# A change to a kernel

A Trainium2 kernel in Tile. Each change is traced through the code before it is run; then its result is given, and at the end why.

## The inputs

From the reference program:

~~~python
kernel_name = 'mk_adj_preln_d4_adj_128_3b6f30'
~~~

The reference program's inputs, by name, type and shape:

~~~text
x: float32 [32, 512, 128]
adj: float32 [512, 512]
L0_gnn_W: float32 [128, 128]
L0_gnn_b: float32 [128]
L1_gnn_w3_w: float32 [128, 256]
L1_gnn_w3_b: float32 [128]
L1_gnn_u3_w: float32 [128, 128]
L1_gnn_u3_b: float32 [128]
L1_gnn_w4_w: float32 [128, 256]
L1_gnn_w4_b: float32 [128]
L1_gnn_w5_w: float32 [128, 256]
L1_gnn_w5_b: float32 [128]
L1_gnn_u5_w: float32 [128, 128]
L1_gnn_u5_b: float32 [128]
L2_gnn_W: float32 [128, 128]
L2_gnn_a_src: float32 [128, 1]
L2_gnn_a_dst: float32 [128, 1]
L3_gnn_w: float32 [128, 128]
L3_gnn_a_src: float32 [128]
L3_gnn_a_dst: float32 [128]
~~~

## The kernel

This version passes the check below. Parts that the changes do not touch are left out, as marked.

~~~python
import heapq
import math
from contextlib import ExitStack
import concourse.bass as bass
import concourse.tile as tile
from concourse import mybir
# ... lines 7 to 13 stand in the diff
EPS = 1e-5
STEPS = 5
SLOPE = 0.2
W = 32
Q = P // W
# ... lines 19 to 30 stand in the diff
class Op:
    def __init__(self, engine, cost, due, emit, delay):
        self.engine, self.cost, self.due, self.emit, self.delay = engine, cost, due, emit, delay
        self.id, self.waits, self.then, self.vals = None, 0, [], []
class Plan:
    DELAY = {"PE": 0.24, "ACT": 0.15, "DVE": 0.12, "POOL": 0.1, "SP": 2.4, "AQ": 2.4}
# ... lines 37 to 42 left out
    def op(self, engine, cost, due, emit, r=(), w=(), delay=None):
        o = Op(engine, cost, due, emit, self.DELAY[engine] if delay is None else delay)
        o.id = len(self.ops)
        before = {}
        for items, writes in ((r, False), (w, True)):
            for item in items:
                v, parts = item if isinstance(item, tuple) else (item, None)
                parts = range(len(v.writers)) if parts is None else [parts]
                if v not in o.vals:
                    o.vals.append(v)
                    v.uses += 1
                for c in parts:
                    before.update((p.id, p) for p in v.writers[c])
                    if writes:
                        before.update((p.id, p) for p in v.readers[c])
        for items, writes in ((r, False), (w, True)):
            for item in items:
                v, parts = item if isinstance(item, tuple) else (item, None)
                for c in range(len(v.writers)) if parts is None else [parts]:
                    if writes:
                        v.writers[c], v.readers[c] = [o], []
                    else:
                        v.readers[c].append(o)
        before.pop(o.id, None)
        for p in before.values():
# ... lines 68 to 74 stand in the diff
            o.tail = o.cost + o.delay + max((q.tail for q in o.then), default=0)
            o.first, o.after = o.waits, len(o.then)
            for q in o.then:
                self.before[q].append(o)
        self.uses = {v: v.uses for o in self.ops for v in o.vals}
        best = math.inf, None
        for last, hurry in self.ends:
            for again in range(6):
                if again:
                    late = self.put_off()
                for o in self.ops:
                    if not again:
                        o.soon = min(o.due, last - o.tail * hurry)
                    else:
                        o.soon = late[o] / self.SLOT if o.at > self.near_end else o.due
                self.attempt()
                if self.end < best[0]:
                    best = self.end, [o.soon for o in self.ops]
# ... lines 93 to 95 left out
        for o, soon in zip(self.ops, best[1]):
# ... lines 97 to 100 left out
    def put_off(self):
        ready = {e: [] for e in self.DELAY}
        busy = dict.fromkeys(self.DELAY, False)
        events, late, now, count = [], {}, 0.0, 0
# ... lines 105 to 108 left out
        while True:
# ... lines 110 to 117 left out
            now, _, kind, o = heapq.heappop(events)
# ... lines 119 to 127 left out
    def attempt(self):
# ... lines 129 to 132 left out
        for o in self.ops:
            o.waits = o.first
        free = {k: list(reversed(v)) for k, v in self.buffers.items()}
# ... lines 136 to 141 left out
        now, count, work, look, left = 0.0, 0, [], 0.0, sum(o.engine == "PE" for o in self.ops)
# ... lines 143 to 146 left out
        def start(e):
# ... lines 148 to 150 left out
            kept = []
# ... lines 152 to 173 left out
        def keep_going():
# ... lines 175 to 193 left out
            post(now + self.IDLE, 1, o)
        def settle(o, same):
            for q in o.then:
                if (q.engine == o.engine == "PE") == same:
                    q.waits -= 1
                    if not q.waits:
                        heapq.heappush(ready[q.engine], (q.soon, q.id))
        for e in ready:
            start(e)
        while events:
            now, _, kind, o = heapq.heappop(events)
            if kind == 2:
                pass
            elif kind == 0:
                busy[o.engine] = False
                settle(o, True)
            else:
                done += o.id is not None
                settle(o, False)
                for v in o.vals:
# ... lines 214 to 219 stand in the diff
        return self.end
@with_exitstack
def gnn_stack(ctx: ExitStack, tc: tile.TileContext, a: dict, out: bass.AP):
    nc = tc.nc
    x, adj = a["x"], a["adj"]
    B, N, D = x.shape
    C = N // P
    sb = ctx.enter_context(tc.tile_pool(name="sb", bufs=1))
    psum = ctx.enter_context(tc.tile_pool(name="psum", bufs=1, space=bass.MemoryType.PSUM))
    dram = ctx.enter_context(tc.tile_pool(name="dram", bufs=1, space=bass.MemoryType.DRAM))
    serial = iter(range(10000))
    def tiles(n, shape, name, pool=sb, dtype=F32):
        return [pool.tile(shape, dtype, name=f"{name}_{next(serial)}") for _ in range(n)]
    def flat(t):
        return t.rearrange("p c k -> p (c k)")
    TOKENS, SMALL = [P, C, D], [P, C]
# ... lines 236 to 251 stand in the diff
        "hv": tiles(2, TOKENS, "hv"),
        "gT": tiles(2, [P, Q, W * C], "gT"),
        "h_gat": tiles(3, [P, C, D + 3], "h_gat"),
# ... lines 255 to 273 stand in the diff
        v.t = tiles(1, shape, name, dtype=dtype)[0]
        return v
# ... lines 276 to 286 stand in the diff
    op("POOL", 0.8, -1000, lambda: make_identity(nc, ident.t), w=[ident])
    op("POOL", 0.1, -999, lambda: nc.gpsimd.memset(mhalf.t, -0.5), w=[mhalf])
    op("DVE", 0.1, -1000, lambda: nc.vector.memset(warm.t[:, 0, :], 0.0), w=[warm])
    op("ACT", 1.4, -1000, lambda: nc.scalar.activation(warm.t[:, 1, :1], warm.t[:, 0, :1], AF.Tanh), r=[warm])
    run_up = Val("bank")
# ... lines 292 to 294 left out
    op("PE", 0.43 * RUN_UP, -1002, turn_nothing, r=[warm], w=[run_up])
    xs = []
    for b in range(B):
        v = Val("x", C)
        op("SP", 0.5, -1002 if b == 0 else max(-995 + b, STEPS * b - 20) if b >= 8 else -995 + b,
           lambda v=v, b=b: nc.sync.dma_start(v.t, x[b].rearrange("(c p) d -> p c d", p=P)), w=[v], delay=(3.75, 5.2, 4.5, 5)[b] if b < 4 else 3)
        xs.append(v)
    adj_sb = Val("e", C)
    for c in range(C):
# ... lines 304 to 316 stand in the diff
    for l, w in ((2, "L2_gnn_W"), (3, "L3_gnn_w")):
        w_aug[l] = fixed([P, D + 3], f"w_aug{l}", 2)
        op("SP", 0.45, -990.5, lambda l=l, w=w: nc.sync.dma_start(w_aug[l].t[:, :D], a[w]), w=[w_aug[l][0]], delay=5)
        a_pair[l] = fixed([P, 2], f"a_pair{l}", 2)
        for i, k in enumerate(("src", "dst")):
# ... lines 322 to 327 stand in the diff
        p = Val("bank")
        turned.append(p)
        def turn_adj(c=c, p=p):
            for m in range(C):
                nc.tensor.transpose(p.t[:, m, :], adj_sb.t[:, c, m * P:(m + 1) * P], ident.t)
        op("PE", C * TURN, -800, turn_adj, r=[adj_sb[c], ident], w=[p])
        op("ACT", A, -800, lambda c=c, p=p: nc.scalar.copy(adjT.t[:, :, c * P:(c + 1) * P], p.t), r=[p], w=[adjT[c]])
        if c % 2 == 0:
            junk = Val("r")
            op("ACT", 0.7, -801, lambda c=c, junk=junk: nc.scalar.activation(
                flat(junk.t), adj_sb.t[:, c, :], AF.Copy, accum_out=deg.t[:, c:c + 1]), r=[adj_sb[c]], w=[junk, deg[c]])
    def block(t, m):
        return t[:, m, m * P:(m + 1) * P]
    diag = Val("v", C)
# ... lines 342 to 364 stand in the diff
    op("ACT", 0.25, -900, lambda: nc.scalar.mul(minus.t, ident.t, -1.0), r=[ident], w=[minus])
    def transposed(dues, *group, then=()):
        dues = dues if isinstance(dues, tuple) else (dues,) * len(group)
        due = dues[-1]
        p = Val("bank", len(group))
        t = fixed([P, len(group), P], "wT")
# ... lines 371 to 377 stand in the diff
            op("ACT", 0.1 + 0.12 * plain, due, lambda: nc.scalar.copy(t.t[:, :plain, :], p.t[:, :plain, :]), r=[p], w=[t])
        for i in range(plain, len(group)):
            op("ACT", 0.25, due, lambda i=i: nc.scalar.mul(t.t[:, i, :], p.t[:, i, :], group[i][1]), r=[p], w=[t])
        return t
    def halves(k, sign=ident):
        return [(raw[k], at, sign) for at in (0, D)]
    def one(v):
        return [(v, 0, ident)]
    w0T = transposed(-11.7, (one(w0), 1), then=turned)
    gates = transposed((-700, -9.5, -700, -15.8), (halves("w4"), 1), (one(raw["u3"]), 1), (halves("w3") + halves("w4", minus), 1), (halves("w5"), 1), then=turned)
    u5T = transposed(-15.2, (one(raw["u5"]), 0.5), then=turned)
    gats = transposed(-0.4, (one(w_aug[2]), 1), (one(w_aug[3]), 1))
    gate_b = {}
    for k, u, half in (("w4", "u3", True), ("w3", "u3", True), ("w5", "u5", False)):
        gate_b[k] = fixed([P, 1], "gate_b" + k)
        op("DVE", 0.1, -14, lambda k=k, u=u: nc.vector.tensor_add(gate_b[k].t, raw["b" + k].t, raw["b" + u].t),
           r=[raw["b" + k], raw["b" + u]], w=[gate_b[k]])
        if half:
            op("DVE", 0.1, -14, lambda k=k: nc.vector.tensor_scalar_mul(gate_b[k].t, gate_b[k].t, 0.5), w=[gate_b[k]])
    for i, l in enumerate((2, 3)):
        p = Val("bank")
        op("PE", 0.3, 9, lambda i=i, l=l, p=p: nc.tensor.matmul(p.t[:, 0, :2], gats.t[:, i, :], a_pair[l].t, start=True, stop=True),
           r=[gats, a_pair[l]], w=[p])
# ... lines 401 to 414 left out
    def norm_relu(b, y, due, times=None):
        xb, off, rstd = xs[b], Val("off"), Val("rstd")
        mv, ve = norm_stats(b, due)
        op("POOL", 1.0, due, lambda: nc.gpsimd.tensor_tensor(rstd.t, ve.t, mhalf.t, ALU.pow), r=[ve, mhalf], w=[rstd])
        if times:
            op("DVE", 0.1, due, lambda: nc.vector.tensor_mul(rstd.t, rstd.t, times.t), r=[times], w=[rstd])
        op("DVE", 0.1, due, lambda: nc.vector.scalar_tensor_tensor(off.t, mv.t[:, :, 0], -1.0, rstd.t, op0=ALU.mult, op1=ALU.mult),
           r=[mv, rstd], w=[off])
        for c in range(C):
            op("ACT", 0.385, due, lambda c=c: nc.scalar.activation(
                chunk(y, c), xb.t[:, c, :], AF.Relu, bias=off.t[:, c:c + 1], scale=rstd.t[:, c:c + 1]),
               r=[xb[c], off, rstd], w=[y[c * len(y.writers) // C]])
    def norm_first(b, y):
        xb, off, f = xs[b], Val("off", C), Val("rstd", C)
        mv, ve = norm_stats(b, -802)
        for parts in ((0, 2, 1), (3,)):
# ... lines 431 to 436 left out
            op("POOL", 1.0, -802, lambda some=some: nc.gpsimd.tensor_tensor(
                f.t[:, some], f.t[:, some], mhalf.t[:, some], ALU.pow), r=[mhalf], w=fs)
            op("DVE", 0.1, -801.5, lambda some=some: nc.vector.scalar_tensor_tensor(
                off.t[:, some], mv.t[:, some, 0], -1.0, f.t[:, some], op0=ALU.mult, op1=ALU.mult), r=[mv, *fs], w=offs)
        op("DVE", 0.2, -800.5, lambda: nc.vector.tensor_scalar(
            y.t[:, 0, :], xb.t[:, 0, :], mv.t[:, 0, 0:1], 0.0, op0=ALU.subtract, op1=ALU.max), r=[xb[0], mv], w=[y[0]])
        op("DVE", 0.2, -802, lambda: nc.vector.tensor_scalar_mul(y.t[:, 0, :], y.t[:, 0, :], f.t[:, 0:1]), r=[f[0]], w=[y[0]])
# ... lines 444 to 446 left out
        op("DVE", 0.1, -801, lambda: nc.vector.tensor_scalar_add(dinv.t, deg.t, 1.0), r=[deg], w=[dinv])
        op("POOL", 1.0, -801, lambda: nc.gpsimd.tensor_tensor(dinv.t, dinv.t, mhalf.t, ALU.pow), r=[mhalf], w=[dinv])
    def center_relu(b, y, due):
        xb, st, mv, off, ve, rstd = xs[b], Val("st", C), Val("mv", 2), Val("off", 2), Val("ve"), Val("rstd")
# ... lines 451 to 458 left out
            op("DVE", 0.22, due, aggr, r=[st[2 * a], st[2 * a + 1]], w=[mv[a], off[a]])
            for c in (2 * a, 2 * a + 1):
                op("ACT", 0.385, due, lambda c=c: nc.scalar.activation(
                    y.t[:, c, :], xb.t[:, c, :], AF.Relu, bias=off.t[:, c:c + 1]), r=[xb[c], off[a]], w=[y[c]])
        op("DVE", 0.1, due, lambda: nc.vector.tensor_scalar_add(ve.t, mv.t[:, :, 1], EPS), r=[mv], w=[ve])
# ... lines 464 to 472 stand in the diff
            for c in range(C):
# ... lines 474 to 507 stand in the diff
        for q in range(Q):
# ... lines 509 to 558 stand in the diff
            def times(c=c):
                row = adjT.t[:, c, :]
                terms = [(0, c, row[:, :c * P]), (c, c + 1, diag.t[:, c, :]), (c + 1, C, row[:, (c + 1) * P:])]
                for lo, hi, right in terms:
                    if lo < hi:
                        nc.tensor.matmul(flat(p.t)[:, lo * P:hi * P], h.t[:, c, :], right, start=c == lo == 0,
                                         stop=c == C - 1, skip_group_check=True)
            op("PE", MM, due, times, r=[h[c], adjT, diag[c]], w=[p, m])
# ... lines 567 to 574 stand in the diff
                nc.tensor.transpose(drow.t[:, c, :], dinv.t[:, c:c + 1].to_broadcast([P, P]), ident.t)
        op("PE", C * TURN, -6.4, turn_dinv, r=[dinv, ident, begun], w=[drow])
        op("DVE", 0.1, -790, lambda: nc.vector.tensor_mul(dinv2.t, dinv.t, dinv.t), r=[dinv], w=[dinv2])
        for m in range(C):
            op("DVE", 0.7, 3.2, lambda m=m: nc.vector.scalar_tensor_tensor(
                anT.t[:, m, :], adjT.t[:, m, :], dinv.t[:, m:m + 1], flat(drow.t), op0=ALU.mult, op1=ALU.mult),
               r=[adjT, dinv, drow], w=[anT[m]])
# ... lines 582 to 593 stand in the diff
                norm_relu(b, y, -797 if b == 1 else due + i, dinv if first else None)
# ... lines 595 to 603 stand in the diff
                for c in range(C):
                    nc.tensor.matmul(p.t[:, c, :], m.t[:, c, :], w0T.t[:, 0, :], start=True, stop=True)
            op("PE", C * MM1, due + i + 3.3, out_mm, r=[m, w0T], w=[p])
            if first:
                for c in range(C):
                    op("DVE", 0.26, due + i - 0.5, lambda b=b, c=c, p=p: nc.vector.scalar_tensor_tensor(
                        xs[b].t[:, c, :], p.t[:, c, :], dinv.t[:, c:c + 1], xs[b].t[:, c, :], op0=ALU.mult, op1=ALU.add),
                       r=[p, dinv], w=[xs[b][c]])
            else:
# ... lines 613 to 640 stand in the diff
            nc.tensor.matmul(flat(gate.t), gates.t[:, 0, :], flat(m.t), start=True, stop=False)
            nc.tensor.matmul(flat(gate.t), gates.t[:, 1, :], flat(hT.t), start=False, stop=True)
        op("PE", 2 * MM, due + 0.2, reset, r=[m, hT, gates], w=[gate])
        op("ACT", A, due - 5, lambda: nc.scalar.activation(flat(r.t), flat(gate.t), AF.Tanh, bias=gate_b["w4"].t, scale=0.5),
           r=[gate, gate_b["w4"]], w=[r])
        op("DVE", V, due - 5, lambda: nc.vector.scalar_tensor_tensor(flat(rh.t), flat(r.t), 1.0, flat(hT.t), op0=ALU.add, op1=ALU.mult),
           r=[r, hT], w=[rh])
        op("PE", MM, due + 0.3, lambda: nc.tensor.matmul(flat(gate.t), gates.t[:, 2, :], flat(m.t), start=False, stop=True,
                                                   skip_group_check=True), r=[m, gates], w=[gate])
        op("ACT", A, due - 5, lambda: nc.scalar.activation(flat(z.t), flat(gate.t), AF.Tanh, bias=gate_b["w3"].t, scale=0.5),
           r=[gate, gate_b["w3"]], w=[z])
        cand, hv, new = Val("bank"), Val("hv"), Val("hT")
        def candidate():
            nc.tensor.matmul(flat(cand.t), gates.t[:, 3, :], flat(m.t), start=True, stop=False)
            nc.tensor.matmul(flat(cand.t), u5T.t[:, 0, :], flat(rh.t), start=False, stop=True)
        op("PE", 2 * MM, due + 0.4, candidate, r=[m, rh, gates, u5T], w=[cand])
        op("ACT", A, due - 5, lambda: nc.scalar.activation(flat(hv.t), flat(cand.t), AF.Tanh, bias=gate_b["w5"].t),
           r=[cand, z, gate_b["w5"]], w=[hv])
        op("DVE", V, due - 5, lambda: nc.vector.tensor_sub(flat(hv.t), flat(hv.t), flat(hT.t)), r=[hT], w=[hv])
        op("DVE", V, due - 5, lambda: nc.vector.scalar_tensor_tensor(flat(hv.t), flat(z.t), 1.0, flat(hv.t), op0=ALU.add, op1=ALU.mult),
           r=[z], w=[hv])
# ... lines 662 to 695 stand in the diff
                op("SP", 0.4, 14 + l, lambda l=l, c=c, far=far: nc.sync.dma_start(
                    maskT[l].t[c * W:(c + 1) * W], far.t[:, :, c, :].rearrange("q i n -> i q n")),
                   r=[far], w=[maskT[l][c]], delay=2.2)
        return maskT
    def gat(b, l, due):
        xb, y, gT, h = xs[b], Val("y", C), Val("gT"), Val("h_gat", 4)
        near = b >= B - NEAR
# ... lines 703 to 712 stand in the diff
            ht = lambda a=a: h.t[:, 2 * a:2 * a + 2]
            def heads(a=a, qt=qt):
                for c in range(2):
                    nc.tensor.matmul(qt()[:, c, :D + 3], gT.t[:, 2 * a + c, :], w_aug[l].t, start=True, stop=True)
            op("PE", 2 * MM1, due + 1.5, heads, r=[gT, w_aug[l]], w=[*qs, h] if a == 0 else [q])
            if near:
                def scores(a=a, qt=qt, ht=ht):
                    for c in range(2):
                        nc.scalar.activation(ht()[:, c, D:D + 3], qt()[:, c, D:D + 3], AF.Exp,
                                             scale=rstd.t[:, 2 * a + c:2 * a + c + 1])
                op("ACT", 0.2, due + 1, scores, r=[q, rstd], w=[h[2 + a]])
                op("DVE", 0.08, due + 1, lambda a=a, ht=ht: nc.vector.tensor_mul(
                    g.t[:, 2 * a:2 * a + 2], ht()[:, :, D], rstd.t[:, 2 * a:2 * a + 2]), r=[rstd, h[2 + a]], w=[g[a]])
                def scale(a=a, qt=qt, ht=ht):
                    for c in range(2):
                        nc.scalar.mul(ht()[:, c, :D], qt()[:, c, :D], g.t[:, 2 * a + c:2 * a + c + 1])
                op("ACT", 2 * 0.385, due + 1.5, scale, r=[q, g[a]], w=[h[a]])
            else:
                op("ACT", 0.1, due + 1, lambda qt=qt, ht=ht: nc.scalar.activation(ht()[:, :, D:D + 3], qt()[:, :, D:D + 3], AF.Exp),
                   r=[q], w=[h[2 + a]])
                op("DVE", 0.335, due + 1.5, lambda qt=qt, ht=ht: nc.vector.tensor_mul(
# ... lines 734 to 747 stand in the diff
                four.t, h.t[:, :, D + 3 - W:]), r=[h], w=[four])
            op("SP", 0.4, due + 1.5, lambda: nc.sync.dma_start(
                line.t, four.t[W - 1::W]), r=[four], w=[line], delay=2.5)
            op("SP", 0.4, due + 1.5, lambda: nc.sync.dma_start(
# ... lines 752 to 759 stand in the diff
        if near:
            def mix_from(js, cs):
                for j in js:
                    for c in cs:
                        nc.tensor.matmul(flat(ps[c // per].t).rearrange("p (c k) -> p c k", c=2)[:, c % per, :D + 1],
                                         e.t[:, j, c * P:(c + 1) * P], h.t[:, j, :D + 1], start=j == 0 and c % per == 0,
                                         stop=j == C - 1, skip_group_check=True)
            for js, cs in [([j], range(C)) for j in range(2 if apart else C)] + [((2, 3), [c]) for c in range(C if apart else 0)]:
                op("PE", len(js) * len(cs) * MM1, due + 4, lambda js=js, cs=cs: mix_from(js, cs),
                   r=[part for j in js for part in (e[j], h[j // 2], h[2 + j // 2])], w=[*ps] if len(js) == 1 else [ps[cs[0]]])
        for a, p in enumerate(ps):
            pt = lambda p=p: flat(p.t).rearrange("p (c k) -> p c k", c=2)
            chunks = range(per * a, per * a + per)
            some = slice(chunks[0], chunks[-1] + 1)
            for c in range(2 if not near else 0):
                def mix(a=a, c=c, pt=pt):
                    i = 2 * a + c
                    for j in range(C):
                        nc.tensor.matmul(pt()[:, c, :D + 1], e.t[:, j, i * P:(i + 1) * P], h.t[:, j, :D + 1],
# ... lines 779 to 782 left out
                op("DVE", 0.335, due + 4, lambda some=some, pt=pt: nc.vector.tensor_mul(
                    v.t[:, some], pt()[:, :, :D], rden.t[:, some, None].to_broadcast([P, 2, D])), r=[p, rden[2 * a], rden[2 * a + 1]], w=[v[a]])
# ... lines 785 to 790 left out
        if l == 2 and near:
            for a in range(2):
                def half(t, a=a):
# ... lines 794 to 796 left out
                op("DVE", 0.335, due + 4, lambda half=half: nc.vector.scalar_tensor_tensor(
                    half(v.t), half(v.t), 0.0, half(xb.t), op0=ALU.max, op1=ALU.add), r=mine, w=[v[a]])
                op("DVE", 0.335, due + 4, lambda half=half: nc.vector.scalar_tensor_tensor(
                    half(xb.t), half(n.t), 1.0, half(v.t), op0=ALU.min, op1=ALU.add), r=[n[a], v[a]], w=mine)
        elif l == 2:
            op("ACT", A, due + 4, lambda: nc.scalar.activation(flat(n.t), flat(v.t), AF.Exp), r=[v], w=[n])
            op("DVE", V, due + 4, lambda: nc.vector.scalar_tensor_tensor(flat(v.t), flat(v.t), 0.0, flat(xb.t), op0=ALU.max, op1=ALU.add),
               r=[xb], w=[v])
            op("DVE", V, due + 4, lambda: nc.vector.scalar_tensor_tensor(flat(xb.t), flat(n.t), 1.0, flat(v.t), op0=ALU.min, op1=ALU.add),
               r=[n, v], w=[xb])
        elif near:
            for a in range(0, C, per):
                op("SP", 0.45, due + 4, lambda a=a: nc.sync.dma_start(
                    out[b].rearrange("(c p) d -> p c d", p=P)[:, a:a + per], xb.t[:, a:a + per]), r=[xb[c] for c in range(a, a + per)])
        else:
            op("SP", 0.95, due + 4, lambda: nc.sync.dma_start(out[b].rearrange("(c p) d -> p c d", p=P), xb.t), r=[xb])
    def begin(b):
        gcn((b, b + 1), STEPS * b - (13.8 if b == 2 else 10))
    def attention(pair):
        for b in (pair, pair + 1):
            gat(b, 2, STEPS * b + LANES * (STEPS - 1) + 3)
            gat(b, 3, STEPS * b + LANES * (STEPS - 1) + 8)
    begin(0)
# ... lines 820 to 834 stand in the diff
            attention(b - 4)
    attention(B - 4)
    attention(B - 2)
    with tc.manual_schedule():
        plan.run()
_INS = ["x", "adj", "L0_gnn_W", "L0_gnn_b", "L1_gnn_w3_w", "L1_gnn_w3_b", "L1_gnn_u3_w", "L1_gnn_u3_b",
# ... lines 841 to 843 left out
def kernel(**inputs):
# ... lines 845 to 856 left out
    for i, (shape, dtype) in enumerate(_OUTS):
        dt = _mybir.dt.from_np(_np.dtype(dtype))
        outs.append(nc.dram_tensor(f"out_{i}_dram", shape, dt, kind="ExternalOutput").ap())
# ... lines 860 to 863 left out
~~~

## The check

Each version is built for the chip and then run in the instruction-level simulator with its race detector on. The run must end, and the outputs must be finite and agree with the reference within bounds. A version can fail by a data race, a semaphore race, a deadlock, NaN or inf, wrong values, a read of memory that it has not written, or a refusal by the build. The simulator fills memory that was never written with NaN and refuses most reads of bytes that still belong to an earlier tile. Tile gives a tile its slot at its first write; tiles of one tag take their slots in the order in which the code first writes them, while other ready work may be reordered; a deadlock over slots is found when the kernel is built.

## Change 1, to the kernel above

~~~diff
--- before.py
+++ after.py
@@ -7,7 +7,9 @@
 from concourse.masks import make_identity
 from concourse._compat import with_exitstack
 F32 = mybir.dt.float32
-BF16 = mybir.dt.bfloat16
+F32R = mybir.dt.float32r
+I32 = mybir.dt.int32
+U8 = mybir.dt.uint8
 AF = mybir.ActivationFunctionType
 ALU = mybir.AluOpType
 P = 128
@@ -19,12 +21,15 @@
 NEAR = 4
 EARLY = 6
 FAR0, FAR1 = 2, 2
-IDLE_FROM = 1420
+IDLE_FROM = 1342
 RUN_UP = 8
 LANES = 6
+SPLIT = 4096.0
+UPPER = -4096
 class Val:
     def __init__(self, kind, parts=1):
         self.kind, self.uses, self.t = kind, 0, None
+        self.then_free = None
         self.writers, self.readers = [[] for _ in range(parts)], [[] for _ in range(parts)]
     def __getitem__(self, c):
         return self, c
@@ -68,7 +73,7 @@
             p.then.append(o)
         o.waits = len(before)
         self.ops.append(o)
-    SLOT = 10.3
+    SLOT = 9.7
     def run(self):
         self.before = {o: [] for o in self.ops}
         for o in reversed(self.ops):
@@ -214,6 +219,8 @@
                     v.uses -= 1
                     if not v.uses and v.kind:
                         free[v.kind].append(v.t)
+                    elif not v.uses and v.then_free:
+                        free[v.then_free[0]].extend(v.then_free[1])
             for e in ready:
                 start(e)
         self.order, self.end = order, now if done == len(self.ops) else math.inf
@@ -236,16 +243,17 @@
     plan = Plan({
         "bank": tiles(8, TOKENS, "bank", psum),
         "lane": list(range(LANES)),
-        "x": tiles(13, TOKENS, "x"),
-        "h": tiles(LANES, [P, 2, 2 * D], "h"),
+        "x": tiles(9, TOKENS, "x"),
+        "h": tiles(6, TOKENS, "h"),
         "sq": tiles(2, [P, Q, W * C], "sq"),
         "far": tiles(4, [Q, W, Q, W * C], "far", dram),
         "hT": tiles(LANES + 2, TOKENS, "hT"),
         "y": tiles(2, TOKENS, "y"),
-        "pair": tiles(3, [P, 2, 2 * D], "pair"),
-        "m": tiles(LANES + 1, TOKENS, "m"),
-        "S": tiles(2, [P, 4, 2 * D], "S"),
-        "half": tiles(6, [P, 2 * P], "half"),
+        "cut": tiles(2, TOKENS, "cut"),
+        "upper": tiles(2, TOKENS, "upper", dtype=F32R),
+        "lower": tiles(2, TOKENS, "lower", dtype=F32R),
+        "across": tiles(3, TOKENS, "across", dtype=F32R),
+        "m": tiles(2, TOKENS, "m"),
         "r": tiles(2, TOKENS, "r"),
         "rh": tiles(4, TOKENS, "rh"),
         "z": tiles(3, TOKENS, "z"),
@@ -255,19 +263,19 @@
         "four": tiles(2, [P, Q, W], "four"),
         "row": tiles(2, [P, N], "row"),
         "line": tiles(4, [C, Q, W], "line", dram),
-        "e": tiles(3, [P, C, N], "e"),
+        "e": tiles(2, [P, C, N], "e"),
         "v": tiles(2, TOKENS, "v"),
-        "mask": tiles(2, [P, N], "mask", dtype=BF16),
+        "mask": tiles(2, [P, N], "mask", dtype=U8),
         "st": tiles(4, [P, C, 6], "st"),
         "mv": tiles(4, [P, C, 2], "mv"),
         "ve": tiles(4, SMALL, "ve"),
         "rstd": tiles(8, SMALL, "rstd"),
         "off": tiles(6, SMALL, "off"),
         "rden": tiles(3, SMALL, "rden"),
-    }, [(167, 0.1), (181, 0.05)], 1300,
+    }, [(167, 0.1), (181, 0.05)], 1228,
         IDLE_FROM, lambda v: nc.tensor.transpose(v.t[:, 0, :], ident.t, ident.t))
     op = plan.op
-    MM, MM1, TURN = 0.858, 0.224, 0.111
+    MM, MM1, TURN, MR = 0.858, 0.224, 0.111, 0.216
     V, A = 0.61, 0.585
     def fixed(shape, name, parts=1, dtype=F32):
         v = Val(None, parts)
@@ -276,11 +284,12 @@
     raw = {}
     def column(v):
         return v if len(v.shape) == 2 else v.rearrange("(p o) -> p o", o=1)
-    def load(name, shape, src, due, queue="SP", cost=0.45, delay=4.7):
-        v = fixed(shape, name)
-        q = {"SP": nc.sync, "POOL": nc.gpsimd, "AQ": nc.scalar}[queue]
-        op(queue if queue != "AQ" else "ACT", cost, due, lambda: q.dma_start(v.t, src), w=[v], delay=delay)
+    def load(name, shape, src, due, kind=None, delay=4.7):
+        v = Val(kind) if kind else fixed(shape, name)
+        op("SP", 0.45, due, lambda: nc.sync.dma_start(matrix(v)[:, :shape[1]], src), w=[v], delay=delay)
         return v
+    def matrix(v):
+        return flat(v.t) if len(v.t.shape) == 3 else v.t
     ident = fixed([P, P], "ident")
     mhalf = fixed(SMALL, "mhalf")
     warm = Val("hv")
@@ -304,13 +313,13 @@
         e, q = (("ACT", nc.scalar), ("SP", nc.sync))[c % 2]
         op(e, 0.45, -1001, lambda c=c, q=q: q.dma_start(adj_sb.t[:, c, :], adj[c * P:(c + 1) * P, :]),
            w=[adj_sb[c]], delay=(3.2, 4.7, 4.4, 4.9)[c])
-    w0 = load("w0", [P, D], a["L0_gnn_W"], -993.9, delay=5.6)
+    w0 = load("w0", [P, D], a["L0_gnn_W"], -993.9, "m", delay=5.6)
     b0 = load("b0", [P, D], bass.AP(tensor=a["L0_gnn_b"].tensor, offset=a["L0_gnn_b"].offset,
                                     ap=[[0, P], [1, D]]), -993.4)
     op("DVE", 0.2, -38.7, lambda: nc.vector.tensor_scalar_add(b0.t, b0.t, -1.0), w=[b0])
     for k in ("w4", "w3", "w5", "u3", "u5"):
         src = a[f"L1_gnn_{k}_w"]
-        raw[k] = load(k, [P, src.shape[1]], src, -994.5 if k in ("w4", "w3") else -993.3)
+        raw[k] = load(k, [P, src.shape[1]], src, -994.5 if k in ("w4", "w3") else -993.3, "rh" if k[0] == "w" else "z")
     for k in ("w4", "w3", "w5", "u3", "u5"):
         raw["b" + k] = load("b" + k, [P, 1], column(a[f"L1_gnn_{k}_b"]), -991.5)
     w_aug, a_pair = {}, {}
@@ -322,6 +331,7 @@
             op("SP", 0.45, -990.4, lambda l=l, i=i, k=k: nc.sync.dma_start(
                 a_pair[l].t[:, i:i + 1], column(a[f"L{l}_gnn_a_{k}"])), w=[a_pair[l][i]], delay=2.4)
     adjT = fixed([P, C, N], "adjT", C)
+    adjT.then_free = "x", [adjT.t[:, c, :].rearrange("p (k d) -> p k d", k=C) for c in range(C)]
     deg, dinv = fixed(SMALL, "deg", C), fixed(SMALL, "dinv")
     turned = []
     for c in range(C):
@@ -342,23 +352,26 @@
     for m in range(C):
         op("DVE", 0.26, -800 + 0.7 * m, lambda m=m: nc.vector.tensor_add(diag.t[:, m, :], block(adjT.t, m), ident.t),
            r=[adjT, ident], w=[diag[m]])
-    def right_factors(mT, due, passing=False):
-        made = Val("e", 4) if passing else fixed([P, C, N], "made", 4)
-        def quarter(a, n):
-            return mT.t[:, 2 * a:2 * a + 2, n * 2 * P:(n + 1) * 2 * P]
-        f = {0: (lambda: quarter(0, 0), mT), 3: (lambda: quarter(1, 0), mT), 5: (lambda: quarter(1, 1), mT)}
-        f |= {k: (lambda i=i: made.t[:, i].rearrange("p (k n) -> p k n", k=2), made[i]) for i, k in enumerate((2, 1, 4, 6))}
-        for k, u, v in ((2, (0, 1), 0), (1, (1, 1), 2), (4, (1, 1), None), (6, (1, 0), 1)):
-            op("DVE", 0.62, due, lambda k=k, u=u, v=v: nc.vector.tensor_sub(
-                f[k][0](), quarter(*u), quarter(0, 1) if v is None else f[v][0]()),
-               r=[mT, *([f[v][1]] if v else [])], w=[f[k][1]])
-        return f
-    of_adj = right_factors(adjT, -3.6)
-    def edges(l, c, mask, at, due, *then):
+    def factors_of(mT, name, due):
+        upper, lower, across = [fixed([P, C, N], name + k, C, dtype=F32R) for k in ("1", "2", "3")]
+        for c in range(C):
+            cut = Val("cut")
+            op("DVE", 0.35, due, lambda c=c, cut=cut: nc.vector.tensor_scalar(
+                flat(cut.t).bitcast(I32), mT.t[:, c, :].bitcast(I32), UPPER, None, op0=ALU.bitwise_and), r=[mT[c]], w=[cut])
+            op("ACT", A, due, lambda c=c, cut=cut: nc.scalar.copy(upper.t[:, c, :], flat(cut.t)), r=[cut], w=[upper[c]])
+            op("DVE", V, due, lambda c=c, cut=cut: nc.vector.tensor_sub(
+                lower.t[:, c, :], mT.t[:, c, :], flat(cut.t)), r=[mT[c], cut], w=[lower[c]])
+            op("ACT", A, due, lambda c=c: nc.scalar.mul(
+                lower.t[:, c, :], lower.t[:, c, :].bitcast(F32), SPLIT), w=[lower[c]])
+            op("DVE", V, due, lambda c=c, cut=cut: nc.vector.tensor_sub(
+                across.t[:, c, :], lower.t[:, c, :].bitcast(F32), flat(cut.t)), r=[lower[c], cut], w=[across[c]])
+        return upper, lower, across
+    of_adj = factors_of(adjT, "adj", -3.6)
+    def edges(l, c, mask, due, *then):
         def compare():
-            nc.vector.tensor_scalar(at(), adjT.t[:, c, :], 0.0, None, op0=ALU.is_gt)
+            nc.vector.tensor_scalar(mask.t, adjT.t[:, c, :], 0.0, None, op0=ALU.is_gt)
             if l == 2:
-                nc.vector.scalar_tensor_tensor(at()[:, c * P:(c + 1) * P], block(adjT.t, c), -1.0, ident.t,
+                nc.vector.scalar_tensor_tensor(mask.t[:, c * P:(c + 1) * P], block(adjT.t, c), -1.0, ident.t,
                                                op0=ALU.mult, op1=ALU.is_lt)
         op("DVE", 0.35 if l == 3 else 0.6, due, compare, r=[adjT, ident, *then], w=[mask])
     minus = fixed([P, P], "minus")
@@ -371,7 +384,7 @@
         for i, (parts, _) in enumerate(group):
             def turns(i=i, parts=parts):
                 for k, (v, at, sign) in enumerate(parts):
-                    nc.tensor.matmul(p.t[:, i, :], v.t[:, at:at + D], sign.t, start=k == 0, stop=k == len(parts) - 1)
+                    nc.tensor.matmul(p.t[:, i, :], matrix(v)[:, at:at + D], sign.t, start=k == 0, stop=k == len(parts) - 1)
             op("PE", len(parts) * MM1, dues[i], turns, r=[ident, minus, *then] + [q[0] for q in parts], w=[p[i]])
         plain = sum(f == 1 for _, f in group)
         if plain:
@@ -464,9 +477,7 @@
         op("POOL", 1.0, due, lambda: nc.gpsimd.tensor_tensor(rstd.t, ve.t, mhalf.t, ALU.pow), r=[ve, mhalf], w=[rstd])
         return rstd
     def chunk(h, c):
-        if h.kind not in ("h", "pair"):
-            return h.t[:, c, :]
-        return h.t.rearrange("p a (f l) -> p a l f", l=2)[:, c // 2, c % 2, :]
+        return h.t[:, c, :]
     def to_features(y, due, *then):
         p = Val("bank")
         def turns():
@@ -474,34 +485,18 @@
                 nc.tensor.transpose(p.t[:, c, :], chunk(y, c), ident.t)
         op("PE", C * TURN, due, turns, r=[y, ident], w=[p, *then])
         return p
-    def shuttle(src, squares, dst, halves, due, soon):
+    def shuttle(src, squares, dst, due, soon, inner="(c j)"):
         sq, far = Val("sq"), Val("far", Q)
-        if halves:
-            for a in range(2):
-                op("DVE", 0.34, soon, lambda a=a: nc.vector.transpose(
-                    sq.t.rearrange("p q (a j l) -> p a q l j", a=2, l=2)[:, a],
-                    flat(src.t).rearrange("p (a l q i) -> p a q l i", a=2, l=2, q=Q)[:, a]), r=[src], w=[sq])
-        else:
-            op("DVE", 0.61, soon, lambda: nc.vector.transpose(
-                sq.t.rearrange("p q (c j) -> p q c j", c=C), flat(src.t).rearrange(squares, c=C, q=Q)), r=[src], w=[sq])
+        op("DVE", 0.61, soon, lambda: nc.vector.transpose(
+            sq.t.rearrange(f"p q {inner} -> p q c j", c=C), flat(src.t).rearrange(squares, c=C, q=Q)), r=[src], w=[sq])
         for k in range(Q):
             op("SP", 0.44, due, lambda k=k: nc.sync.dma_start(
                 far.t[:, :, k, :].rearrange("q i f -> i q f"), sq.t[k * W:(k + 1) * W]), r=[sq], w=[far[k]], delay=4)
-        if halves:
-            for a in range(2):
-                op("SP", 0.4, due, lambda a=a: nc.sync.dma_start(
-                    dst.t[:, a, :].rearrange("p (k f) -> p k f", k=Q),
-                    far.t.rearrange("q i k (a f) -> a (q i) k f", a=2)[a]), r=[far], w=[dst[a]], delay=5)
-        else:
-            op("SP", 0.4, due, lambda: nc.sync.dma_start(
-                dst.t if dst.kind != "h" else dst.t.rearrange("p a (k f) -> p (a k) f", k=2), far.t.rearrange("q i k f -> (q i) k f")),
-               r=[far], w=[dst], delay=5)
+        op("SP", 0.4, due, lambda: nc.sync.dma_start(dst.t, far.t.rearrange("q i k f -> (q i) k f")), r=[far], w=[dst], delay=5)
     def shuttle_first(h, hT, due, soon):
         sq, far = Val("sq"), Val("far", Q)
-        for a in range(2):
-            op("DVE", 0.34, soon, lambda a=a: nc.vector.transpose(
-                sq.t.rearrange("p k (a l i) -> p a k l i", a=2, l=2)[:, a],
-                h.t.rearrange("p a (k j l) -> p a k l j", k=Q, l=2)[:, a]), r=[h[a]], w=[sq])
+        op("DVE", 0.61, soon, lambda: nc.vector.transpose(
+            sq.t.rearrange("p k (c i) -> p k c i", c=C), h.t.rearrange("p c (k j) -> p k c j", k=Q)), r=[h], w=[sq])
         for q in range(Q):
             op("SP", 0.44, due, lambda q=q: nc.sync.dma_start(
                 far.t[:, :, q, :].rearrange("k j f -> j k f"), sq.t[q * W:(q + 1) * W]), r=[sq], w=[far[q]], delay=4)
@@ -509,50 +504,30 @@
             op("SP", 0.4, due, lambda q=q: nc.sync.dma_start(
                 hT.t.rearrange("p c (q i) -> q p c i", q=Q)[q], far.t.rearrange("k j q (c i) -> q (k j) c i", c=C)[q]),
                r=[far[q]], w=[hT[q]], delay=5)
-    def products(h1, h2, factors, due):
-        x1, x2, S = (h1[0], h1[1]), (h2[0], h2[1]), Val("S", 4)
-        HV, HM, HA = 0.34, 2 * 0.432, 0.26
-        def part(item):
-            v, a = item
-            return v.t[:, a, :]
-        def combine(o, u, v, f):
-            op("DVE", HV, due - 5, lambda: f(part(o), part(u), part(v)), r=[u, v], w=[o])
-        add, sub = nc.vector.tensor_add, nc.vector.tensor_sub
-        combine(S[2], x1[0], x2[0], sub)
-        combine(S[0], x2[0], x2[1], add)
-        combine(S[1], S[0], x1[0], sub)
-        combine(S[3], x1[1], S[1], sub)
-        m1, m2, p1, u2, u4, r, t = Val("m", 2), Val("m", 2), Val("half"), Val("half"), Val("half"), Val("bank"), Val("bank")
-        def times(r, item, k, fresh, *also):
-            def two():
-                u = part(item).rearrange("p (f l) -> p l f", l=2)
-                for l in range(2):
-                    nc.tensor.matmul(low(r), u[:, l, :], factors[k][0]()[:, l, :], start=fresh and l == 0, stop=l == 1,
-                                     skip_group_check=not fresh)
-            op("PE", HM, due, two, r=[item, factors[k][1]], w=[r, *also])
-        def copy(o, r, out):
-            op("ACT", HA, due - 6, lambda: nc.scalar.copy(out(), low(r)), r=[r], w=[o])
-        def low(v):
-            return flat(v.t)[:, :2 * P]
-        def high(v):
-            return flat(v.t)[:, 2 * P:]
-        def add_up(o, u, out):
-            op("DVE", HV, due - 5, lambda: nc.vector.tensor_add(out(), u.t, low(t)), r=[u, t], w=[o])
-        times(r, x1[0], 0, True, m1, m2, t, p1, u2, u4)
-        copy(p1, r, lambda: p1.t)
-        times(t, x1[1], 3, True)
-        add_up(m1[0], p1, lambda: low(m1))
-        times(r, S[1], 1, False)
-        copy(u2, r, lambda: u2.t)
-        times(t, S[2], 4, True)
-        times(r, S[0], 2, False)
-        copy(u4, r, lambda: u4.t)
-        add_up(m2[1], u4, lambda: high(m2))
-        times(t, x2[1], 6, False)
-        add_up(m2[0], u2, lambda: low(m2))
-        times(r, S[3], 5, False)
-        copy(m1[1], r, lambda: high(m1))
-        return m1, m2
+    def in_three(h, turned, factors, due):
+        cut, upper, lower, across = Val("cut"), Val("upper"), Val("lower"), Val("across")
+        upper_of, lower_of, across_of = factors
+        def rows(t, c):
+            return t.rearrange("p k (j c) -> p c (k j)", c=C)[:, c] if turned else t[:, c, :]
+        op("DVE", 0.35, due - 5, lambda: nc.vector.tensor_scalar(
+            flat(cut.t).bitcast(I32), flat(h.t).bitcast(I32), UPPER, None, op0=ALU.bitwise_and), r=[h], w=[cut])
+        op("ACT", A, due - 5, lambda: nc.scalar.copy(flat(upper.t), flat(cut.t)), r=[cut], w=[upper])
+        op("DVE", V, due - 5, lambda: nc.vector.tensor_sub(flat(lower.t), flat(h.t), flat(cut.t)), r=[h, cut], w=[lower])
+        op("DVE", V, due - 5, lambda: nc.vector.scalar_tensor_tensor(
+            flat(across.t), flat(cut.t), 1 + 1 / SPLIT, flat(h.t), op0=ALU.mult, op1=ALU.subtract), r=[h, cut], w=[across])
+        p, m = Val("bank"), Val("m")
+        def times(left, right, first):
+            for c in range(C):
+                nc.tensor.matmul(flat(p.t), rows(left.t, c), right.t[:, c, :], start=first and c == 0, stop=c == C - 1,
+                                 skip_group_check=True)
+        def first_two():
+            times(upper, upper_of, True)
+            times(lower, lower_of, False)
+        op("PE", 8 * MR, due, first_two, r=[upper, lower, upper_of, lower_of], w=[p])
+        op("ACT", A, due - 6, lambda: nc.scalar.mul(flat(p.t), flat(p.t), 1 + 1 / SPLIT), w=[p])
+        op("PE", 4 * MR, due, lambda: times(across, across_of, False), r=[across, across_of], w=[p, m])
+        op("ACT", A, due - 6, lambda: nc.scalar.copy(flat(m.t), flat(p.t)), r=[p], w=[m])
+        return m
     def product(h, due):
         p, m = Val("bank"), Val("m")
         for c in range(C):
@@ -567,8 +542,7 @@
         op("ACT", A, due, lambda: nc.scalar.copy(flat(m.t), flat(p.t)), r=[p], w=[m])
         return m
     def normalized(begun):
-        anT = fixed([P, C, N], "anT", C)
-        drow = Val("bank")
+        anT, drow = Val("e", C), Val("bank")
         dinv2 = fixed(SMALL, "dinv2")
         def turn_dinv():
             for c in range(C):
@@ -582,12 +556,12 @@
             op("DVE", 0.26, -1, lambda m=m: nc.vector.scalar_tensor_tensor(
                 block(anT.t, m), ident.t, dinv2.t[:, m:m + 1], block(anT.t, m), op0=ALU.mult, op1=ALU.add),
                r=[ident, dinv2], w=[anT[m]])
-        return anT, right_factors(anT, -16.5, True)
+        return factors_of(anT, "an", -16.5)
     factors = {}
     def gcn(pair, due):
         first, ys = pair[0] < 4, []
         for i, b in enumerate(pair):
-            y = Val("y", C) if first else Val("pair", 2)
+            y = Val("y", C)
             if b == 0:
                 norm_first(b, y)
             else:
@@ -595,9 +569,9 @@
             op("DVE", V, due + i + 3.8, lambda b=b: nc.vector.tensor_add(
                 xs[b].t, xs[b].t, b0.t[:, None, :].to_broadcast([P, C, D])), r=[b0], w=[xs[b]])
             ys.append(y)
-        ms = [product(y, due + i) for i, y in enumerate(ys)] if first else products(*ys, factors["an"], due + 1)
+        ms = [product(y, due + i) if first else in_three(y, False, factors["an"], due + i) for i, y in enumerate(ys)]
         if b == 1:
-            factors["anT"], factors["an"] = normalized(ms[0])
+            factors["an"] = normalized(ms[0])
         for i, (b, m) in enumerate(zip(pair, ms)):
             p = Val("bank")
             def out_mm(m=m, p=p):
@@ -613,28 +587,23 @@
                 op("DVE", V, due + i + 1.5, lambda b=b, p=p: nc.vector.tensor_add(flat(xs[b].t), flat(xs[b].t), flat(p.t)),
                    r=[p], w=[xs[b]])
     third = Val(None)
-    def ggnn(pair, due):
-        hs, hTs, lanes = [], [], []
-        for b in pair:
-            lane, h, hT = Val("lane"), Val("h", 2), Val("hT", Q)
-            op("SP", 0.0, due - 3, lambda: None, r=[xs[b]], w=[lane], delay=0)
-            op("SP", 0.0, due - 3, lambda: None, r=[lane], w=[h], delay=0)
-            norm_relu(b, h, due - 2)
-            if FAR0 <= b < B - FAR1:
-                shuttle_first(h, hT, due - 2.5, due - 3)
-            else:
-                p = to_features(h, due - 2, hT)
-                op("ACT", A, due - 2, lambda p=p, hT=hT: nc.scalar.copy(flat(hT.t), flat(p.t)), r=[p], w=[hT])
-            hs.append(h)
-            hTs.append(hT)
-            lanes.append(lane)
+    def ggnn(b, due):
+        lane, h, hT = Val("lane"), Val("h", C), Val("hT", Q)
+        op("SP", 0.0, due - 3, lambda: None, r=[xs[b]], w=[lane], delay=0)
+        op("SP", 0.0, due - 3, lambda: None, r=[lane], w=[h], delay=0)
+        norm_relu(b, h, due - 2)
+        if FAR0 <= b < B - FAR1:
+            shuttle_first(h, hT, due - 2.5, due - 3)
+        else:
+            p = to_features(h, due - 2, hT)
+            op("ACT", A, due - 2, lambda: nc.scalar.copy(flat(hT.t), flat(p.t)), r=[p], w=[hT])
+        turned = False
         for s in range(STEPS):
             now = due + LANES * s
-            ms = products(*hs, of_adj, now)
-            if pair[0] == 4 and s == 0:
-                op("SP", 0.0, now, lambda: None, r=[ms[0]], w=[third], delay=0)
-            for i, b in enumerate(pair):
-                hs[i], hTs[i] = step(b, s, ms[i], hTs[i], now + i, lanes[i])
+            m = in_three(h, turned, of_adj, now)
+            if b == 4 and s == 0:
+                op("SP", 0.0, now, lambda: None, r=[m], w=[third], delay=0)
+            h, turned, hT = step(b, s, m, hT, now, lane)
     def step(b, s, m, hT, due, lane):
         gate, r, rh, z = Val("bank"), Val("r"), Val("rh"), Val("z")
         def reset():
@@ -662,34 +631,29 @@
         op("DVE", V, due - 5, lambda: nc.vector.scalar_tensor_tensor(flat(new.t), flat(hv.t), 0.5, flat(hT.t), op0=ALU.mult, op1=ALU.add),
            r=[hv, hT], w=[new])
         last = s == STEPS - 1
-        h = None if last else Val("h", 2)
+        h = Val("h", C)
         if not EARLY <= due < STEPS * B:
             p = to_features(new, due + 2, *([] if last else [h]))
             if last:
                 op("DVE", V, due + 2, lambda: nc.vector.tensor_add(flat(xs[b].t), flat(xs[b].t), flat(p.t)),
                    r=[p, lane], w=[xs[b]])
             else:
-                for a in range(2):
-                    op("ACT", 0.35, due + 1, lambda a=a: nc.scalar.copy(
-                        h.t[:, a, :].rearrange("p (f l) -> p l f", l=2), p.t[:, 2 * a:2 * a + 2, :]), r=[p], w=[h[a]])
-            return h, new
-        if not last:
-            shuttle(new, None, h, True, due, due - 5)
-            return h, new
-        h = Val("h", 2)
-        shuttle(new, "p (c q i) -> p q c i", h, False, due, due - 5)
-        op("DVE", V, due + 2, lambda: nc.vector.tensor_add(
-            xs[b].t.rearrange("p c (k j) -> p k c j", k=Q), xs[b].t.rearrange("p c (k j) -> p k c j", k=Q),
-            h.t.rearrange("p a (k c j) -> p (a k) c j", k=2, c=C)), r=[h, lane], w=[xs[b]])
-        return None, new
+                op("ACT", A, due + 1, lambda: nc.scalar.copy(flat(h.t), flat(p.t)), r=[p], w=[h])
+            return h, False, new
+        shuttle(new, "p (c q i) -> p q c i", h, due, due - 5, "(j c)")
+        if last:
+            op("DVE", V, due + 2, lambda: nc.vector.tensor_add(
+                xs[b].t.rearrange("p c (k j) -> p k c j", k=Q), xs[b].t.rearrange("p c (k j) -> p k c j", k=Q),
+                h.t.rearrange("p k (j c) -> p k c j", c=C)), r=[h, lane], w=[xs[b]])
+        return h, True, new
     def masks(begun):
-        maskT = {l: fixed([P, Q, N], f"maskT{l}", C, dtype=BF16) for l in (2, 3)}
+        maskT = {l: fixed([P, Q, N], f"maskT{l}", C, dtype=U8) for l in (2, 3)}
         for l in (2, 3):
             far = Val(None, C)
-            far.t = tiles(1, [Q, W, C, N], f"far_mask{l}", dram, BF16)[0]
+            far.t = tiles(1, [Q, W, C, N], f"far_mask{l}", dram, U8)[0]
             for c in range(C):
                 part = Val("mask", 1)
-                edges(l, c, part, lambda part=part: part.t, -2.7 + l, begun)
+                edges(l, c, part, -2.7 + l, begun)
                 op("SP", 0.4, 14 + l, lambda c=c, far=far, part=part: nc.sync.dma_start(
                     far.t[:, :, c, :].rearrange("q i n -> (q i) n"), part.t), r=[part], w=[far[c]], delay=2.2)
             for c in range(C):
@@ -703,10 +667,11 @@
         if near:
             rstd, g = center_relu(b, y, due), Val("off", 2)
             pT = to_features(y, due + 1, gT)
-            op("ACT", A, due + 1, lambda: nc.scalar.copy(flat(gT.t), flat(pT.t)), r=[pT], w=[gT])
+            op("ACT", A, due + 1, lambda: nc.scalar.copy(
+                gT.t.rearrange("p q (c i) -> p c q i", c=C), pT.t.rearrange("p c (q i) -> p c q i", q=Q)), r=[pT], w=[gT])
         else:
             norm_relu(b, y, due)
-            shuttle(y, "p (c q j) -> p q c j", gT, False, due + 0.5, due)
+            shuttle(y, "p (c q j) -> p q c j", gT, due + 0.5, due)
         qs = Val("bank"), Val("bank")
         for a, q in enumerate(qs):
             qt = lambda q=q: flat(q.t).rearrange("p (c k) -> p c k", c=2)
@@ -734,14 +699,14 @@
                     ht()[:, :, :D], qt()[:, :, :D], ht()[:, :, D:D + 1].to_broadcast([P, 2, D])), r=[q, h[2 + a]], w=[h[a]])
         exps = [h[2], h[3]]
         row, e = Val("row"), Val("e", C)
-        rows, masked, mask = (lambda t: t), maskT[l], lambda j: maskT[l].t[:, j, :]
         if near:
             pr = Val("bank")
             def spread():
                 for k in range(Q):
-                    nc.tensor.transpose(pr.t[:, k, :], h.t[:, k, D + 2:D + 3].to_broadcast([P, P]), ident.t)
+                    nc.tensor.transpose(flat(pr.t).rearrange("p (c k i) -> p k c i", c=C, k=Q)[:, k],
+                                        h.t[:, k, D + 2:D + 3].to_broadcast([P, P]), ident.t)
             op("PE", C * TURN, due + 2, spread, r=[*exps, ident], w=[pr, e])
-            row, rows, masked, mask = pr, flat, kept[0], lambda j: kept[1](l, j)
+            row = pr
         else:
             four, line = Val("four"), Val("line")
             op("DVE", 0.2, due + 1.5, lambda: nc.vector.transpose(
@@ -752,8 +717,8 @@
                 row.t, line.t.rearrange("c q i -> (c q i)").unsqueeze(0).to_broadcast([P, N])), r=[line], w=[row, e], delay=7)
         for j in range(C):
             op("DVE", 0.68, due + 3, lambda j=j: nc.vector.scalar_tensor_tensor(
-                e.t[:, j, :], rows(row.t), h.t[:, j, D + 1:D + 2], mask(j), op0=ALU.max, op1=ALU.mult),
-               r=[row, h[2 + j // 2], masked], w=[e[j]])
+                e.t[:, j, :], matrix(row), h.t[:, j, D + 1:D + 2], maskT[l].t[:, j, :], op0=ALU.max, op1=ALU.mult),
+               r=[row, h[2 + j // 2], maskT[l]], w=[e[j]])
         apart = near and l == 3 and b == B - 1
         per = 1 if apart else 2
         ps, rden, v, n = [Val("bank") for _ in range(C // per)], Val("rden", C), Val("v", 2), Val("r", 2)
@@ -820,15 +785,8 @@
     for b in range(0, B, 2):
         if b + 2 < B:
             begin(b + 2)
-        if b + 2 == B - 2:
-            anT = factors["anT"]
-            def at(l, c):
-                return anT.t.bitcast(BF16).rearrange("p c n -> p (c n)").rearrange("p (l c n) -> p l c n", l=2, c=C)[:, l - 2, c, :]
-            kept = anT, at
-            for l in (2, 3):
-                for c in range(C):
-                    edges(l, c, anT[(l - 2) * 2 + c // 2], lambda l=l, c=c: at(l, c), STEPS * B - 10)
-        ggnn((b, b + 1), STEPS * b)
+        for i in (b, b + 1):
+            ggnn(i, STEPS * i)
         if b == 4:
             maskT = masks(third)
         if b >= 4:
~~~

### Trace

**Step 1, the diff in order.**
- Dtypes F32R, I32, U8 replace BF16. IDLE_FROM, SLOT and the 1300 constant shrink. SPLIT and UPPER are new.
- `Val.then_free` and its `elif` hand adjT's four slices to tag "x".
- Pools: x 13 to 9, m 7 to 2, e 3 to 2; pair, S and half go; cut, upper, lower and across come; mask becomes U8.
- `load` can borrow m, rh or z tiles; `matrix` flattens them.
- `right_factors` becomes `factors_of`, and `edges` writes only `mask.t`.
- `chunk`, `shuttle` and `shuttle_first` lose the interleaved form; `shuttle` gains `inner`.
- `products` (seven products) becomes `in_three`.
- anT moves to an "e" tile; `gcn` and `ggnn` work per graph; `step` gives (h, turned, new).
- Masks become U8. Near graphs copy gT permuted, `spread` permutes its output, and the mask is always maskT. The `kept` masks go.

**Step 2, space.** Freed per partition: x 8 KiB, anT 8, made 8, pair 6, S 8, half 6, m 10, e 8, masks 5, weights 4.5, about 71.5 KiB. Added: six factor tiles of 8 KiB = 48, cut 4, upper 4, lower 4, across 6, total 66 KiB. The total shrinks.

**Step 3, does the three-product algebra hold?** Left h = u + l, right R = U + V. The first two matmul sets give uU + 4096·lV. Times (1 + 1/4096): uU + 4096lV + uU/4096 + lV. The left `across` is cut·(1+1/4096) − h = u/4096 − l; the right is 4096V − U. Their product is uV − uU/4096 − 4096lV + lU. The sum is uU + uV + lU + lV, as wanted. The mask 0xFFFFF000 leaves 12 significant bits; l also fits 12, and both across terms are multiples of the last bit with at most 12 bits. How many bits float32r keeps, the Trainium skill does not say. For raw-bit mode, the Trainium skill (DVE scalar operands) says an immediate is a raw 32-bit pattern, which suits the integer −4096.

**Step 4, PSUM in `in_three`.** `start=first and c == 0` occurs once, for upper c=0, over 512 columns, one bank. c=1..3 and lower c=0..3 add. ACT then executes `nc.scalar.mul(flat(p.t), flat(p.t), ...)` in fp32. Does the later across product add or overwrite? The PSUM page of the Trainium skill says ACT writes leave the written-bits alone, and a matmul without the first flag adds where a bit is set. All 512 columns were set by the first matmuls, so it adds. The `w=[p]` chain orders PE, ACT, PE, ACT.

**Step 5, layout from `shuttle(..., "(j c)")`.** Feature k·32+j, token c·128+q·32+i: sq partition k·32+i, column q,(j c). far is [q,i,k,(j c)] and dst partition q·32+i holds [k,(j c)]. `rows` takes "p k (j c) -> p c (k j)": token chunk c, features in order, step 4, with k step 128 = 32·4, so one dimension suffices. The last-step add uses "p k (j c) -> p k c j" against x's "p c (k j)", the same element. Both agree.

**Step 6, borrowed tiles.** w0 takes one of two m tiles, w4/w3/w5 three of four rh, u3/u5 two of three z. `matrix(v)[:, :shape[1]]` gives 128 or 256 columns of 512. Each is released by its `transposed` reader, leaving one slot meanwhile. raw names are still written before `turns` reads them. The simulated planner's body is partly left out, so a stall cannot be excluded, only not shown.

**Step 7, x slices of adjT.** The release happens after the last user completes: products, diag, factors, masks at b == 4. No near-path read of adjT remains, since the `edges(... STEPS * B - 10)` block is gone. Each slice is 512 floats, shaped [P,4,128], as TOKENS. Sound.

**Step 8, last-step h.** `h = Val("h", C)` is made even on the non-shuttled last step, but `*([] if last else [h])` keeps it out of every op, so it takes no slot. Each lane keeps one h; the next is taken after the old has been read.

**Step 9, U8 masks.** The comparison yields 0 or 1, exact in one byte. maskT partition c·32+i, column q, row of N: neighbour token c·128+q·32+i. The `e` product reads it as a DVE tensor from SBUF, converted on read.

**Step 10, near attention order.** The new copy is `gT.t.rearrange("p q (c i) -> p c q i") <- pT "p c (q i)"`. So gT[:, k, c·32+i] is token c·128+k·32+i. `heads` uses `gT.t[:, 2 * a + c, :]` as stationary, so row c'·32+i of chunk k is that token. `spread` puts chunk k at "(c k i)", token order, and maskT matches. Output chunks stay in token order. Fine so far.

**Step 11, does the per-token rstd follow that order?** `center_relu` applies only `bias=off` and leaves scaling to rstd. `ve` comes from `mv.t[:, :, 1]`, indexed by partition p and chunk c of `xb.t[:, c, :]`, so rstd[p, c] belongs to token c·128+p. The consumer reads `scale=rstd.t[:, 2 * a + c:2 * a + c + 1]` on `qt()[:, c, D:D+3]`.
- First trip a=0, c=0: row 32 is token 128 (c'=1, k=0, i=0), but rstd[32, 0] is token 32's.
- Middle, chunk 1: row 0 is token 32, but rstd[0, 1] is token 128's.
- Last, chunk 3: row 127 is token 511, and rstd[127, 3] matches; row 0 is token 96 against token 384's value.

Only rows whose partition block equals the chunk number match, a quarter of them. `g`, built from the same rstd, scales the features wrongly as well. Earlier gT was a flat copy, so the orders matched. No printed line permutes rstd.

**Step 12, how large is it?** It touches the last NEAR = 4 graphs, both attention layers. Token standard deviations over 128 features differ by several percent or more. Scores and features are mis-scaled by that; averaging over neighbours dilutes it. The result is finite. The bound is unseen, though an exact 24-bit splitting suggests that it is tight.

**Step 13, `spread` output.** A [P,4,32] fp32 view of one bank; 4-byte elements land by their own pattern. Whether the builder accepts this output shape against a [P,P] input is not printed.

**Step 14, weighing.** Space, the algebra, written-bits and the turned layout hold. The certain fault on every schedule is rstd in token order against permuted rows for near graphs. The forecast is wrong values, with a pass left possible if the bounds are loose enough to hide the diluted error.

Verdict before the run: it gives wrong values (chance of passing: 36 in 100).

### Result

The version read memory that it had not written, or went out of bounds.

~~~text
RuntimeError: Attempt to read data for sbuf tensor adjT_121_184 (id: 93) accessed memory that's partially uninitialized
~~~

## Trying a fix

The message names `adjT`, read before all of its bytes were written. `turn_adj` fills it by columns: the copy for c writes `adjT.t[:, :, c * P:(c + 1) * P]` and declares `adjT[c]`, so part c is column block c of all four rows. The new `factors_of` reads a whole row, `mT.t[:, c, :]`, and declares only `mT[c]`. For c = 0 the planner may issue the mask operation after the first copy, when columns 0 to 127 exist and 128 to 511 do not. The `r=[mT[c]]` brought by the change set this off; `right_factors` declared `mT`. `anT` is written by rows, so there the part was enough. A repair has to make each row read wait for all parts, in both operations that read `mT`. Declaring `mT` does that for either layout. The printed readers in `edges`, `diag`, `times` and `normalized` already declare `adjT` whole.

~~~diff
--- before.py
+++ after.py
@@ -358,8 +358,8 @@
             cut = Val("cut")
             op("DVE", 0.35, due, lambda c=c, cut=cut: nc.vector.tensor_scalar(
-                flat(cut.t).bitcast(I32), mT.t[:, c, :].bitcast(I32), UPPER, None, op0=ALU.bitwise_and), r=[mT[c]], w=[cut])
+                flat(cut.t).bitcast(I32), mT.t[:, c, :].bitcast(I32), UPPER, None, op0=ALU.bitwise_and), r=[mT], w=[cut])
             op("ACT", A, due, lambda c=c, cut=cut: nc.scalar.copy(upper.t[:, c, :], flat(cut.t)), r=[cut], w=[upper[c]])
             op("DVE", V, due, lambda c=c, cut=cut: nc.vector.tensor_sub(
-                lower.t[:, c, :], mT.t[:, c, :], flat(cut.t)), r=[mT[c], cut], w=[lower[c]])
+                lower.t[:, c, :], mT.t[:, c, :], flat(cut.t)), r=[mT, cut], w=[lower[c]])
             op("ACT", A, due, lambda c=c: nc.scalar.mul(
                 lower.t[:, c, :], lower.t[:, c, :].bitcast(F32), SPLIT), w=[lower[c]])
~~~

Both row reads now come after all four copies into `adjT`, so no unwritten column can be read. No tile is added. The wait adds edges only from writers of the same matrix, which closes no cycle, though the plan's order shifts. The larger risk is the second fault of step 11: near graphs use `rstd` in token order on permuted rows, which the stopped run could not show. Whether the bounds hide that is open. Chance of passing: 45 in 100.

The patched version read memory that it had not written, or went out of bounds.

~~~text
RuntimeError: Attempt to read data for sbuf tensor hT_29_92 (id: 21) accessed memory that's uninitialized
~~~

### A second try, on top of the first

The first fault is gone: `adjT` is no longer named, and another fault that it hid now shows. Counting `tiles` names, 29 is the first `hT` tile, and the reversed free list likely hands it out first. In `ggnn` the ACT copy became `lambda: nc.scalar.copy(flat(hT.t), flat(p.t))`, without `p=p, hT=hT`. Emission comes after the plan is built, when `h, turned, hT = step(...)` has rebound `hT` to the last step's value. The copy then fills that value's tile, and step 0 reads its own `hT` unwritten. The lambda must bind `hT` where it is made. No other printed lambda has its name rebound so. Step 11's mismatch also stands: near `rstd` is in token order on permuted rows. Normalizing before the transpose, as far graphs do, cures it.

~~~diff
--- before.py
+++ after.py
@@ -597,5 +597,5 @@
         else:
             p = to_features(h, due - 2, hT)
-            op("ACT", A, due - 2, lambda: nc.scalar.copy(flat(hT.t), flat(p.t)), r=[p], w=[hT])
+            op("ACT", A, due - 2, lambda p=p, hT=hT: nc.scalar.copy(flat(hT.t), flat(p.t)), r=[p], w=[hT])
         turned = False
         for s in range(STEPS):
@@ -666,5 +666,5 @@
         near = b >= B - NEAR
         if near:
-            rstd, g = center_relu(b, y, due), Val("off", 2)
+            norm_relu(b, y, due)
             pT = to_features(y, due + 1, gT)
             op("ACT", A, due + 1, lambda: nc.scalar.copy(
@@ -681,21 +681,8 @@
                     nc.tensor.matmul(qt()[:, c, :D + 3], gT.t[:, 2 * a + c, :], w_aug[l].t, start=True, stop=True)
             op("PE", 2 * MM1, due + 1.5, heads, r=[gT, w_aug[l]], w=[*qs, h] if a == 0 else [q])
-            if near:
-                def scores(a=a, qt=qt, ht=ht):
-                    for c in range(2):
-                        nc.scalar.activation(ht()[:, c, D:D + 3], qt()[:, c, D:D + 3], AF.Exp,
-                                             scale=rstd.t[:, 2 * a + c:2 * a + c + 1])
-                op("ACT", 0.2, due + 1, scores, r=[q, rstd], w=[h[2 + a]])
-                op("DVE", 0.08, due + 1, lambda a=a, ht=ht: nc.vector.tensor_mul(
-                    g.t[:, 2 * a:2 * a + 2], ht()[:, :, D], rstd.t[:, 2 * a:2 * a + 2]), r=[rstd, h[2 + a]], w=[g[a]])
-                def scale(a=a, qt=qt, ht=ht):
-                    for c in range(2):
-                        nc.scalar.mul(ht()[:, c, :D], qt()[:, c, :D], g.t[:, 2 * a + c:2 * a + c + 1])
-                op("ACT", 2 * 0.385, due + 1.5, scale, r=[q, g[a]], w=[h[a]])
-            else:
-                op("ACT", 0.1, due + 1, lambda qt=qt, ht=ht: nc.scalar.activation(ht()[:, :, D:D + 3], qt()[:, :, D:D + 3], AF.Exp),
-                   r=[q], w=[h[2 + a]])
-                op("DVE", 0.335, due + 1.5, lambda qt=qt, ht=ht: nc.vector.tensor_mul(
-                    ht()[:, :, :D], qt()[:, :, :D], ht()[:, :, D:D + 1].to_broadcast([P, 2, D])), r=[q, h[2 + a]], w=[h[a]])
+            op("ACT", 0.1, due + 1, lambda qt=qt, ht=ht: nc.scalar.activation(ht()[:, :, D:D + 3], qt()[:, :, D:D + 3], AF.Exp),
+               r=[q], w=[h[2 + a]])
+            op("DVE", 0.335, due + 1.5, lambda qt=qt, ht=ht: nc.vector.tensor_mul(
+                ht()[:, :, :D], qt()[:, :, :D], ht()[:, :, D:D + 1].to_broadcast([P, 2, D])), r=[q, h[2 + a]], w=[h[a]])
         exps = [h[2], h[3]]
         row, e = Val("row"), Val("e", C)
~~~

The bound names make the copy fill the `hT` that step 0 reads. With `norm_relu` each token is scaled while its row still matches `rstd`, and near graphs share the far graphs' scoring. No tile is added, and near graphs give up one `off` value. What remains is a shifted plan, slots borrowed by the weights, the number of bits that float32r keeps, and any third fault that the stopped runs hid. Chance of passing: 60 in 100.

The patched version passed the check.

The run confirms that both stops are gone and the outputs are within bounds, though the patched version was not run on a chip. Both read faults are cured. For `anT`, `r=[mT]` adds order: each row waits for four parts where one sufficed. The `rstd` part is not proven to be needed. It gives up the overlap of near `rstd` with Relu and heads, and leaves `center_relu` without a printed caller. The hand-out order of tiles was a guess at left-out lines, and the lines that call `emit` are left out too; `op` itself only stores it.

## Why change 1 failed

The first rule is in `op`: a bare Val expands to every part, while `v[c]` orders an op only against part c. The old `right_factors` protected these reads with `r=[mT, ...]` on the whole Val. Likely the first early read is the `bitwise_and`; the message names no instruction, and the `tensor_sub` had the same gap.

The second rule is Python's: a lambda without a default looks its name up when it is called, and `plan.run()` comes after every `ggnn` has returned. Before the change, `lambda p=p, hT=hT` fixed the value at once. The planner's lists still named the right Val, so the order looked sound while the bytes went elsewhere.

A chip would be harmed by both, though this is not run: the adjacency factors, in the columns not yet copied, and the first step of the graphs that take the `to_features` path, would be computed from whatever bytes SBUF holds.

The trace in hindsight. No step compared the declared parts with the bytes read. Step 1 only named `factors_of`, step 3 worked out its algebra, and step 7 followed the release of `adjT`, never its first reads.

Step 8 looked at the values of `h` in `ggnn` and `step` and missed the late binding two lines above the loop.

Step 11's index mismatch recounts correctly, but no run showed it: the first two stopped earlier, and the patched version removed it together with the second fault. Step 12 guessed at tight bounds, and step 14 turned that guess into the forecast. The failure forecast came, but of another kind.

To carry over. Where a hand-written planner takes dependencies by part, compare each part's written slice with each reader's slice, above all when a new reader narrows a whole-tile dependency to one part: column blocks and rows can share an index. Check too that deferred lambdas bind names which a later loop rebinds.
